# A change to a kernel

A Trainium2 kernel in raw Bass. Each change is traced through the code before it is run; then its result is given, and at the end why.

## The inputs

From the reference program:

~~~python
kernel_name = 'mk_adaln_d2_jaxref_r8_474e20'
~~~

The reference program's inputs, by name, type and shape:

~~~text
L0_attn_hidden_states: float32 [8, 256, 256]
L0_attn_W_DKV_w: float32 [64, 256]
L0_attn_W_DKV_b: float32 [64]
L0_attn_W_UK_w: float32 [2048, 64]
L0_attn_W_UK_b: float32 [2048]
L0_attn_W_UV_w: float32 [2048, 64]
L0_attn_W_UV_b: float32 [2048]
L0_attn_W_KR_w: float32 [64, 128]
L0_attn_W_KR_b: float32 [64]
L0_attn_W_DQ_w: float32 [192, 256]
L0_attn_W_DQ_b: float32 [192]
L0_attn_W_UQ_w: float32 [2048, 192]
L0_attn_W_UQ_b: float32 [2048]
L0_attn_W_QR_w: float32 [64, 128]
L0_attn_W_QR_b: float32 [64]
L0_attn_W_O_w: float32 [256, 2048]
L0_attn_W_O_b: float32 [256]
L0_ffn_router_w: float32 [8, 256]
L0_ffn_gate_w: float32 [8, 688, 256]
L0_ffn_up_w: float32 [8, 688, 256]
L0_ffn_down_w: float32 [8, 256, 688]
L0_c: float32 [8, 256]
L0_wmod: float32 [256, 1536]
L1_attn_Wc: float32 [256, 64]
L1_attn_bc: float32 [64]
L1_attn_Wcq: float32 [64, 256]
L1_attn_bcq: float32 [256]
L1_attn_Wqr: float32 [64, 128]
L1_attn_bqr: float32 [128]
L1_attn_Wckv: float32 [256, 64]
L1_attn_bckv: float32 [64]
L1_attn_Wck: float32 [64, 256]
L1_attn_bck: float32 [256]
L1_attn_Wkr: float32 [256, 128]
L1_attn_bkr: float32 [128]
L1_attn_Wv: float32 [64, 256]
L1_attn_bv: float32 [256]
L1_attn_Wo: float32 [256, 256]
L1_attn_bo: float32 [256]
L1_ffn_gate_w: float32 [256, 8]
L1_ffn_w_gate_up: float32 [8, 256, 1024]
L1_ffn_w_down: float32 [8, 512, 256]
L1_ffn_shared_gate_up: float32 [256, 1024]
L1_ffn_shared_down: float32 [512, 256]
L1_c: float32 [8, 256]
L1_wmod: float32 [256, 1536]
~~~

## The kernel

This version passes the check below. Parts that the changes do not touch are left out, as marked.

~~~python
from contextlib import ExitStack
import numpy as np
import concourse.bass as bass
from concourse import mybir
F32 = mybir.dt.float32
U32 = mybir.dt.uint32
ALU = mybir.AluOpType
ACT = mybir.ActivationFunctionType
AX = mybir.AxisListType.X
P = 128
NBATCH, SEQ, HID = 8, 256, 256
TOK = NBATCH * SEQ
TILES = TOK // P
TPB = SEQ // P
HC = HID // P
NH = 16
QC, KVC, D0 = 192, 64, 128
# ... lines 18 to 22 left out
NE = 8
# ... lines 24 to 26 left out
NSPARSE = (2 * TOK + NE * (P - 1)) // P
EPS = 1e-5
SA, CA, GA, SB, CB, GB = range(6)
CT_SA, CT_CA = 0, 2
class Sems:
    def __init__(self, nc, ctx):
        self.nc, self.all = nc, []
        ctx.callback(self.free)
    def free(self):
        self.nc.clear_and_free_semaphores(self.all)
        self.nc.all_engine_barrier()
    def __call__(self, name):
        self.all.append(self.nc.alloc_semaphore(name))
        return self.all[-1]
class Steps:
    def __init__(self, eng, sem):
        self.eng, self.sem, self.base, self.n = eng, sem, 0, 0
    def start(self, base):
        self.base, self.n = base, 0
    def done(self, ins):
        self.n += 1
        ins.then_inc(self.sem, 1)
        self.eng.wait_ge(self.sem, self.base + self.n)
ROW_STEPS = 6
def row_scales(dve, own, sb, var_ready, root_done):
    var, rstd, t = sb["var"][:], sb["rstd"][:], sb["root"][:]
    for k in range(TILES):
        ins = dve.bn_aggr(sb["mv"][:, k, :], sb["stats"][:, k, :])
    own.done(ins)
    dve.tensor_scalar(var, sb["mv"][:, :, 1], EPS, None, ALU.add).then_inc(var_ready, 1)
    dve.wait_ge(root_done, 1)
    own.done(dve.reciprocal(rstd, t))
    own.done(dve.tensor_tensor(t, rstd, rstd, ALU.mult))
    own.done(dve.tensor_tensor(t, t, var, ALU.mult))
    own.done(dve.tensor_scalar(t, t, -0.5, 1.5, ALU.mult, ALU.add))
    own.done(dve.tensor_tensor(rstd, rstd, t, ALU.mult))
    dve.scalar_tensor_tensor(sb["shift"][:], sb["mv"][:, :, 0], -1.0, rstd, ALU.mult, ALU.mult).then_inc(root_done, 1)
    dve.wait_ge(root_done, 2)
def row_stats(dve, sb, tile):
    return dve.bn_stats(row(sb["stats"], tile), row(sb["x"], tile))
def row_roots(act, sb, var_ready, root_done):
    act.wait_ge(var_ready, 1)
    act.activation(sb["root"][:], sb["var"][:], ACT.Sqrt).then_inc(root_done, 1)
def row(buf, k):
    return buf[:, bass.ds(k, 1), :].rearrange("p o c -> p (o c)")
# ... lines 72 to 157 stand in the diff
        q = lambda n: sems(f"l0_{n}")
        wlat = s("wlat", [P, HC, QC + 2 * KVC])
        blat = s("blat", [P, 3])
        aq = s("aq", [P, 2, NH * KVC])
        aqb = s("aqb", [P, NH // 2])
        wvo = s("wvo", [P, NH // 2, HID])
# ... lines 164 to 169 stand in the diff
            q("scores"), q("max_ready"), q("exp_done"), q("prob_ready"), q("pT_ps"), q("pT_act"), q("pT_dve"), q("ctx_ps"), q("ctx_sb"),
            q("out_ps"), q("out_read"))
        with ExitStack() as pre:
# ... lines 173 to 191 stand in the diff
                    pe.matmul(ps[0:QC - P, 2 + h // 8, cols], wuq[:, h, P:QC], wuk[:, h, :], start=True, stop=True)
# ... lines 193 to 221 stand in the diff
        ckv = s("ckv", [P, 2, 2, SEQ])
        ckvt = s("ckvt", [P, 2, TPB, KVC])
        qT = s("qT", [P, 2, NH // 2, SEQ])
        mx, sums, rinv = s("mx", [P, 2, 4]), s("sums", [P, 2, 4]), s("rinv", [P, 2, 4])
        prob = s("prob", [P, 2, 4, SEQ])
        probT = s("probT", [P, 4, TPB, P])
# ... lines 228 to 233 stand in the diff
        ACT_UNITS, DVE_UNITS = (0, 1, 5, 6, 7), (2, 3, 4)
        def batches(eng, batch):
            batch(0, 0, True, False)
            with eng.Fori(0, NBATCH // 2 - 1) as k:
                batch(2 * k + 1, 1, False, False)
                batch(2 * k + 2, 0, False, False)
            batch(NBATCH - 1, 1, False, True)
        @block.sync
# ... lines 242 to 247 stand in the diff
            def unit(i, u, b):
                if u != 3 and not (isinstance(i, int) and STEPS * i + u == 0):
                    pe.wait_ge(unit_sb, STEPS * i + u)
                if u == 0:
                    pe.wait_ge(xn_ready, i + 1)
                    for t in range(TPB):
                        for c in range(HC):
                            ins = pe.transpose(U[:, c * SEQ + t * P:c * SEQ + (t + 1) * P], xn[:, t, c * P:(c + 1) * P], ident[:])
                elif u == 1:
                    for c in range(HC):
                        pe.matmul(U[:, 0:SEQ], wlat[:, c, 0:P], hT[:, c, :], start=(c == 0), stop=(c == HC - 1))
                    for c in range(HC):
                        ins = pe.matmul(U[0:QC - P, SEQ:2 * SEQ], wlat[:, c, P:QC], hT[:, c, :], start=(c == 0), stop=(c == HC - 1))
                elif u == 2:
                    for c in range(HC):
                        ins = pe.matmul(U[:, 0:SEQ], wlat[:, c, QC:QC + P], hT[:, c, :], start=(c == 0), stop=(c == HC - 1))
                elif u == 3:
                    for t in range(TPB):
                        ins = pe.transpose(U[:, t * KVC:(t + 1) * KVC], ckv[0:KVC, b, 0, t * P:(t + 1) * P], ident[0:KVC, 0:KVC])
# ... lines 267 to 315 left out
            pe.wait_ge(zeroed, 1)
# ... lines 317 to 326 left out
        def _(act):
# ... lines 328 to 347 left out
            def batch(i, b, first, last):
                for st in range(STEPS):
                    n = STEPS * i + st
                    act.wait_ge(pT_ps, n + 1)
                    act.activation(probT[:, 0:2, :, :].rearrange("p h k q -> p (h k q)"), ps[:, 4, :], ACT.Copy).then_inc(pT_act, 1)
# ... lines 353 to 363 left out
        def _(dve):
# ... lines 365 to 382 left out
            def maxima(n, st):
                dve.wait_ge(scores, n + 1)
                own.done(dve.tensor_reduce(mx[:, st % 2, :], S(st).rearrange("p b (h k) -> p (b h) k", h=2), AX, ALU.max))
                dve.tensor_scalar(mx[:, st % 2, :], mx[:, st % 2, :], -SCALE0, None, ALU.mult).then_inc(max_ready, 1)
# ... lines 387 to 395 left out
            def add_bias(tile):
                dve.wait_ge(out_ps, tile + 1)
                dve.tensor_tensor(y[:], O, bo[:], ALU.add).then_inc(out_read, 1)
# ... lines 399 to 404 left out
            def batch(i, b, first, last):
                if not first:
                    own.start(before + per_batch * (i - 1))
                for st in range(STEPS):
# ... lines 409 to 411 left out
                    if st == 0 and not last:
# ... lines 413 to 415 left out
                    if not (last and st == STEPS - 1):
# ... lines 417 to 421 left out
                    if not (last and st + 2 >= STEPS):
                        maxima(n + 2, st)
                    if finished:
                        residual(tile, i if st else i - 1)
                    if not last and st in DVE_UNITS:
                        unit(i + 1, st, 1 - b)
# ... lines 428 to 436 stand in the diff
            maxima(0, 0)
            maxima(1, 1)
            divide(0, 0)
            per_batch = 2 * STEPS + 4
            before = own.n + per_batch - 2
            batches(dve, batch)
            context(STEPS * NBATCH - 1, STEPS - 1)
            add_bias(TILES - 1)
            residual(TILES - 1, NBATCH - 1)
def attention1(nc, io, sb, modd):
    with ExitStack() as ctx:
        s = lambda n, shape: ctx.enter_context(nc.sbuf_tensor(f"l1_{n}", shape, F32))
        sems = Sems(nc, ctx)
        q = lambda n: sems(f"l1_{n}")
        wlat = s("wlat", [P, HC, P])
        blat = s("blat", [P, 1])
# ... lines 453 to 455 left out
        bo = s("bo", [1, HID])
        ones = s("ones", [1, P])
# ... lines 458 to 462 left out
        cT = s("cT", [P, P])
# ... lines 464 to 474 left out
        ps = ctx.enter_context(nc.psum_tensor("l1_ps", [P, 8, 512], F32))
        var_ready, root_done, loaded, own_s, onesd = q("var_ready"), q("root_done"), q("loaded"), q("own"), q("ones")
# ... lines 477 to 481 left out
        block = ctx.enter_context(nc.Block())
        LOADS = 10
        ident = sb["ident"]
# ... lines 485 to 503 left out
        def _(sp):
            for dst, name in ((wlat, "l1_wlat"), (blat, "l1_blat"), (wqkv, "l1_wqkv"), (wkr, "l1_wkr"), (wo, "l1_wo"), (rope, "l1_rope"),
                              (btok, "l1_btok"), (bo, "l1_bo")):
                sp.dma_start(dst[:], io[name]).then_inc(loaded, 16)
            sp.dma_start(ga[:], modd[1:2, :, GA * HID:(GA + 1) * HID].to_broadcast([P, NBATCH, HID])).then_inc(loaded, 16)
            sp.dma_start(sb["modb"][:], modd[1:2, :, SB * HID:(CB + 1) * HID].to_broadcast([P, NBATCH, 2 * HID])).then_inc(loaded, 16)
        @block.tensor
        def _(pe):
            def front(t, u):
# ... lines 513 to 529 left out
                pe.matmul(ps[:, bank + 1, :], cT[:], wqkv[:, 384:896], start=False, stop=True).then_inc(tok_ps, 1)
# ... lines 531 to 546 left out
            pe.wait_ge(loaded, 16 * LOADS)
            pe.wait_ge(onesd, 1)
# ... lines 549 to 552 left out
        def _(act):
            def front(t, u, b):
                act.activation(xn[:], row(sb["x"], t), ACT.Identity, scale=sb["rstd"][:, bass.ds(t, 1)],
                               bias=sb["shift"][:, bass.ds(t, 1)]).then_inc(xn_ready, 1)
# ... lines 557 to 562 left out
                act.activation(cT[:], ps[:, 1, 0:P], ACT.Identity, bias=blat[:]).then_inc(lat_sb, 1)
# ... lines 564 to 572 left out
                act.activation(v[:, bass.ds(t, 1), :, :].rearrange("p o d j -> p j (o d)"), heads(ps[:, bank + 1, 256:512]),
                               ACT.Copy).then_inc(tok_sb, 1)
# ... lines 575 to 577 left out
            def turn(t, u, i, first, left):
# ... lines 579 to 583 left out
                act.activation(oT[:].rearrange("p c q -> p (c q)"), ps[:, 6, 0:HID], ACT.Copy).then_inc(oT_sb, 1)
            act.wait_ge(loaded, 16 * LOADS)
# ... lines 586 to 592 left out
        def _(pool):
            def scores(t, u):
                pool.wait_ge(qk_ready, t + 1)
                if not isinstance(t, int) or t > 1:
                    pool.wait_ge(sc_ready, t - 1)
                score_product(pool, u, NH - POOL_S, NH).then_inc(pool_sprod, 1)
            def turn(t, u, i, first, left):
                pool.wait_ge(p_ready, t + 1)
                value_product(pool, t, u, NH - POOL_V, NH).then_inc(pool_vprod, 1)
                if left >= 2:
                    scores(t + 2, u)
            scores(0, 0)
            scores(1, 1)
            tiles(pool, turn)
        @block.vector
        def _(dve):
            own = Steps(dve, own_s)
            def rotate(t, u):
# ... lines 611 to 617 left out
                dve.tensor_tensor(qk[:, u, :, :, DH:DQK].rearrange("p n h d -> p (n h) d"), rt[:, 0, :, :], rt[:, 1, :, :],
                                  ALU.add).then_inc(qk_ready, 1)
                dve.wait_ge(qk_ready, t + 1)
                score_product(dve, u, 0, NH - POOL_S).then_inc(dve_sprod, 1)
# ... lines 622 to 628 left out
            def probabilities(t, u):
# ... lines 630 to 632 left out
                dve.tensor_tensor(sc[:, u, :, :], sc[:, u, :, :], each(2), ALU.mult).then_inc(p_ready, 1)
            def values(t, u, first):
# ... lines 635 to 639 left out
                dve.tensor_reduce(o[:], vprod[:].rearrange("p i (d j) -> p (i d) j", d=DH), AX, ALU.add).then_inc(o_ready, 1)
            def output(t, b):
                x = row(sb["x"], t)
                dve.wait_ge(out_ps, t + 1)
                dve.tensor_tensor(y[:], ps[:, 7, 0:HID], row(ga, b), ALU.mult).then_inc(out_read, 1)
# ... lines 645 to 660 left out
            dve.memset(ones[:], 1.0).then_inc(onesd, 1)
            dve.wait_ge(loaded, 16 * LOADS)
# ... lines 663 to 670 left out
def mixture(nc, io, sb, modd, l, xs, ys, out):
    F, FC = ((F0, F0C), (F1, F1C))[l]
    ne = NE + l
    nt = NSPARSE
    FP = FC * P
    half = F // 2
    with ExitStack() as ctx:
        s = lambda n, shape, dt=F32: ctx.enter_context(nc.sbuf_tensor(f"m{l}_{n}", shape, dt))
        sems = Sems(nc, ctx)
        q = lambda n: sems(f"m{l}_{n}")
# ... lines 681 to 684 left out
        eid = s("eid", [1, nt], U32)
        w_loaded = q("w_loaded")
        keep = s("keep", [P, TILES, HID]) if l else None
        with ExitStack() as rc:
            t_ = lambda n, shape, dt=F32: rc.enter_context(nc.sbuf_tensor(f"r{l}_{n}", shape, dt))
            part_sems = Sems(nc, rc)
            r = lambda n, part_sems=part_sems: part_sems(f"r{l}_{n}")
# ... lines 692 to 708 left out
            own_s, loaded, h_ready, hT_ps, hT_sb, logits, masks, ranks, diff, e2, pos_ready, sent = (
                r("own"), r("loaded"), r("h_ready"), r("hT_ps"), r("hT_sb"), r("logits"), r("masks"),
                r("ranks"), r("diff"), r("e2"), r("pos_ready"), r("sent"))
            if l:
                xT, sg, gu, aT = t_("xT", [P, 2, HC, P]), t_("sg", [P, F]), t_("gu", [P, 2, F]), t_("aT", [P, FC, P])
                xT_ready, g_ps, u_ps, silu_done, a_ready, aT_ps, aT_sb, y_ps, y_sb = (
# ... lines 715 to 725 left out
            block = rc.enter_context(nc.Block())
            @block.sync
            def _(sp):
                sp.dma_start(wr[:], io[f"l{l}_wr"]).then_inc(loaded, 16)
                sp.dma_start(cst[:, 0:2 * P + 96], io["cst"]).then_inc(loaded, 16)
                if l:
                    sp.dma_start(wg[:, :, NE, :], io["l1_wg"][:, :, NE, :]).then_inc(shared_loaded, 16)
                    sp.dma_start(wu[:, :, NE, :], io["l1_wu"][:, :, NE, :]).then_inc(shared_loaded, 16)
                    sp.dma_start(wd[:, NE * FC:, :], io["l1_wd"][:, NE * FC:, :]).then_inc(shared_loaded, 16)
                sp.dma_start(wd[:, 0:NE * FC, :], io[f"l{l}_wd"][:, 0:NE * FC, :]).then_inc(w_loaded, 16)
                for c in range(HC):
                    sp.dma_start(wg[:, c, 0:NE, :], io[f"l{l}_wg"][:, c, 0:NE, :]).then_inc(w_loaded, 16)
                    sp.dma_start(wu[:, c, 0:NE, :], io[f"l{l}_wu"][:, c, 0:NE, :]).then_inc(w_loaded, 16)
            @block.scalar
            def _(act):
                row_roots(act, sb, var_ready, root_done)
                act.wait_ge(root_done, 2)
                def rows(tile, t):
                    act.activation(xn[:, t, :], row(sb["x"], tile), ACT.Identity, scale=sb["rstd"][:, bass.ds(tile, 1)],
                                   bias=sb["shift"][:, bass.ds(tile, 1)]).then_inc(xn_ready, 1)
                def channels(tile, t):
# ... lines 747 to 749 left out
                    act.activation(hT[:, t, :, :].rearrange("p c q -> p (c q)"), ps[:, t, 0:HID], ACT.Copy).then_inc(hT_sb, 1)
# ... lines 751 to 763 left out
                def xt(t, u):
                    if not isinstance(t, int) or t > 1:
                        act.wait_ge(u_ps, 2 * t - 2)
                    act.activation(xT[:, u, :, :].rearrange("p c q -> p (c q)"), row(keep, t), ACT.Copy).then_inc(xT_ready, 1)
                def silu(t):
                    for n in range(2):
# ... lines 770 to 772 left out
                        act.activation(sg[:, n * half:(n + 1) * half], ps[:, G[n], 0:half], ACT.Silu).then_inc(silu_done, 1)
                def at(t):
                    act.wait_ge(aT_ps, t + 1)
                    act.activation(aT[:].rearrange("p k q -> p (k q)"), ps[:, AT, :], ACT.Copy).then_inc(aT_sb, 1)
# ... lines 777 to 785 left out
            def _(pe):
                pe.wait_ge(loaded, 32)
# ... lines 788 to 804 left out
                def gate_up(t, u):
                    pe.wait_ge(xT_ready, t + 1)
                    for n in range(2):
                        for w, bank, signal in ((wg, G[n], g_ps), (wu, U[n], u_ps)):
                            for c in range(HC):
                                ins = pe.matmul(ps[:, bank, 0:half], xT[:, u, c, :], w[:, c, NE, n * half:(n + 1) * half],
                                                start=(c == 0), stop=(c == HC - 1))
                            ins.then_inc(signal, 1)
# ... lines 813 to 817 left out
                def down(t):
                    pe.wait_ge(aT_sb, t + 1)
                    if not isinstance(t, int) or t > 0:
                        pe.wait_ge(y_sb, t)
                    for k in range(FC):
                        ins = pe.matmul(ps[:, Y, 0:HID], aT[:, k, :], wd[:, NE * FC + k, :], start=(k == 0), stop=(k == FC - 1))
                    ins.then_inc(y_ps, 1)
# ... lines 825 to 828 left out
                def last(t):
# ... lines 830 to 834 left out
            def _(dve):
# ... lines 836 to 838 left out
                with dve.Fori(0, NBATCH) as i:
                    for t in range(TPB):
                        tile = TPB * i + t
                        dve.wait_ge(xn_ready, tile + 1)
                        dve.tensor_tensor(xn[:, t, :], xn[:, t, :], row(sb["modb"], i)[:, HID:2 * HID], ALU.mult).then_inc(scaled, 1)
                        dve.wait_ge(scaled, tile + 1)
                        dve.wait_ge(hT_sb, tile + 1)
                        dve.tensor_tensor(hcur[:, t, :], xn[:, t, :], row(sb["modb"], i)[:, 0:HID], ALU.add).then_inc(h_ready, 1)
                dve.wait_ge(loaded, 32)
# ... lines 848 to 860 left out
                dve.tensor_tensor(v(4), v(2), v(3), ALU.add).then_inc(masks, 1)
# ... lines 862 to 899 left out
                def mul(t, u):
                    for n in range(2):
                        dve.wait_ge(silu_done, 2 * t + n + 1)
                        dve.wait_ge(u_ps, 2 * t + n + 1)
                        dve.tensor_tensor(gu[:, u, n * half:(n + 1) * half], sg[:, n * half:(n + 1) * half], ps[:, U[n], 0:half],
                                          ALU.mult).then_inc(a_ready, 1)
# ... lines 906 to 913 left out
            def _(pool):
                with pool.Fori(0, NBATCH) as i:
                    for t in range(TPB):
                        pool.wait_ge(scaled, TPB * i + t + 1)
                        pool.tensor_tensor(row(h, TPB * i + t), xn[:, t, :], row(sb["modb"], i)[:, 0:HID], ALU.add).then_inc(h_kept, 1)
                pool.wait_ge(h_kept, TILES)
                pool.wait_ge(pos_ready, 1)
                for t in range(TILES):
                    for n in range(2):
                        pool.indirect_dma_start(xs[0:NSPARSE * P, :], bass.IndirectOffsetOnAxis(ap=pos[:, n, t:t + 1], axis=0),
                                                h[:, t, :], None, bounds_check=NSPARSE * P - 1).then_inc(sent, 16)
                pool.wait_ge(sent, 16 * 2 * TILES)
        with ExitStack() as ec:
            t_ = lambda n, shape, dt=F32: ec.enter_context(nc.sbuf_tensor(f"e{l}_{n}", shape, dt))
            part_sems = Sems(nc, ec)
            r = lambda n, part_sems=part_sems: part_sems(f"e{l}_{n}")
# ... lines 930 to 936 left out
            pad_zero, x_loaded, xT_ps, xT_sb, g_ps, u_ps, silu_done, a_ready, aT_ps, aT_act, aT_dve, y_ps, y_sb, y_st = (
                r("pad_zero"), [r("x_loaded0"), r("x_loaded1")], r("xT_ps"), r("xT_sb"), r("g_ps"), r("u_ps"), r("silu"), r("a_ready"), r("aT_ps"),
                r("aT_act"), r("aT_dve"), r("y_ps"), r("y_sb"), [r("y_st0"), r("y_st1")])
            block = ec.enter_context(nc.Block())
# ... lines 941 to 943 left out
            def _(sp):
                def load(j, u):
                    src = xs[bass.ds(j * P, P), :]
                    sp.dma_start(xin[:, u, :], src).then_inc(x_loaded[u], 16)
                load(0, 0)
                load(1, 1)
                with sp.Fori(0, (nt - 1) // 2) as i:
                    for u in (0, 1):
                        sp.wait_ge(xT_ps, 2 * i + u + 1)
                        load(2 * i + u + 2, u)
                        sp.wait_ge(y_sb, 2 * i + u + 2)
                        sp.dma_start(ys[bass.ds((2 * i + u) * P, P), :], yo[:, u, :]).then_inc(y_st[u], 16)
                sp.wait_ge(y_sb, nt + 1)
                sp.dma_start(ys[(nt - 1) * P:nt * P, :], yo[:, 0, :]).then_inc(y_st[0], 16)
                sp.wait_ge(y_st[0], 16 * ((nt + 1) // 2))
                sp.wait_ge(y_st[1], 16 * ((nt - 1) // 2))
                sp.wait_ge(x_loaded[1], 16 * ((nt + 1) // 2))
            @block.tensor
            def _(pe):
                def rows(j, u, loads):
                    pe.wait_ge(x_loaded[u], loads)
                    pe.wait_ge(xT_sb, j + 1)
# ... lines 966 to 973 stand in the diff
                            for c in range(HC):
                                ins = pe.matmul(ps[:, bank, 0:half], xT[:, u, c, :],
                                                w[:, c, bass.ds(ej, 1), n * half:(n + 1) * half].rearrange("p o f -> p (o f)"),
                                                start=(c == 0), stop=(c == HC - 1))
                            ins.then_inc(signal, 1)
                def turn(j, u):
                    pe.wait_ge(a_ready, 2 * j + 4)
# ... lines 981 to 988 stand in the diff
                    pe.wait_ge(y_sb, j + 1)
                    for k in range(FC):
                        ins = pe.matmul(ps[:, 7, 0:HID], aT[:, k, :], wd[:, bass.ds(ej * FC + k, 1), :].rearrange("p o c -> p (o c)"),
                                        start=(k == 0), stop=(k == FC - 1))
                    ins.then_inc(y_ps, 1)
# ... lines 994 to 1012 stand in the diff
                    act.wait_ge(xT_ps, j + 1)
                    act.activation(xT[:, u, :, :].rearrange("p c q -> p (c q)"), ps[:, 6, 0:HID], ACT.Copy).then_inc(xT_sb, 1)
                def silu(j, u):
                    for n in range(2):
                        act.wait_ge(g_ps, 2 * j + n + 1)
                        act.wait_ge(a_ready, 2 * j + n + 1)
                        act.activation(sg[:, n * half:(n + 1) * half], ps[:, n, 0:half], ACT.Silu).then_inc(silu_done, 1)
                def at(j):
                    act.wait_ge(aT_ps, j + 1)
                    act.activation(aT[:, 0:NA, :].rearrange("p k q -> p (k q)"), ps[:, 4, 0:NA * P], ACT.Copy).then_inc(aT_act, 1)
                xt(0, 0)
                silu(0, 0)
                xt(1, 1)
                with act.Fori(0, (nt - 1) // 2) as i:
                    at(2 * i)
                    silu(2 * i + 1, 1)
                    xt(2 * i + 2, 0)
                    at(2 * i + 1)
                    silu(2 * i + 2, 0)
                    xt(2 * i + 3, 1)
                at(nt - 1)
            @block.vector
            def _(dve):
# ... lines 1036 to 1040 left out
                def mul(j, u):
                    for n in range(2):
                        dve.wait_ge(silu_done, 2 * j + n + 1)
                        dve.wait_ge(u_ps, 2 * j + n + 1)
                        dve.tensor_tensor(a[:, u, n * half:(n + 1) * half], sg[:, n * half:(n + 1) * half], ps[:, 2 + n, 0:half],
                                          ALU.mult).then_inc(a_ready, 1)
# ... lines 1047 to 1071 left out
        with ExitStack() as fc:
            t_ = lambda n, shape, dt=F32: fc.enter_context(nc.sbuf_tensor(f"c{l}_{n}", shape, dt))
            part_sems = Sems(nc, fc)
            r = lambda n, part_sems=part_sems: part_sems(f"c{l}_{n}")
# ... lines 1076 to 1079 left out
            gb_loaded, x_new, own_s, out_st = r("gb_loaded"), r("x_new"), r("own"), r("out_st")
            block = fc.enter_context(nc.Block())
            @block.sync
            def _(sp):
                sp.dma_start(gb[:], modd[l:l + 1, :, GB * HID:(GB + 1) * HID].to_broadcast([P, NBATCH, HID])).then_inc(gb_loaded, 16)
                if l:
                    for t in range(0, TILES, 2):
                        sp.wait_ge(x_new, t + 2)
                        sp.dma_start(out[t * P:(t + 2) * P, :].rearrange("(t p) c -> p t c", p=P), sb["x"][:, t:t + 2, :]).then_inc(out_st, 16)
                    sp.wait_ge(out_st, 16 * TILES // 2)
            @block.gpsimd
            def _(pool):
                for t in range(TILES):
                    if t >= 4:
                        pool.wait_ge(x_new, t - 3)
                    for n in range(2):
                        pool.indirect_dma_start(g[:, t % 4, n, :], None, ys[0:NSPARSE * P, :],
                                                bass.IndirectOffsetOnAxis(ap=pos[:, n, t:t + 1], axis=0),
                                                bounds_check=NSPARSE * P - 1).then_inc(got[t % 4], 16)
            @block.vector
            def _(dve):
                own = Steps(dve, own_s)
                dve.wait_ge(gb_loaded, 16)
                for t in range(TILES):
                    k = t % 4
                    dve.wait_ge(got[k], 32 * (t // 4 + 1))
                    acc = tmp[:, t % 2, :]
                    own.done(dve.tensor_scalar(acc, g[:, k, 0, :], prob[:, 0, t:t + 1], None, ALU.mult))
                    own.done(dve.scalar_tensor_tensor(acc, g[:, k, 1, :], prob[:, 1, t:t + 1], acc, ALU.mult, ALU.add))
                    if l:
                        own.done(dve.tensor_tensor(acc, acc, keep[:, t, :], ALU.add))
                    own.done(dve.tensor_tensor(acc, acc, gb[:, t // TPB, :], ALU.mult))
                    dve.tensor_tensor(sb["x"][:, t, :], sb["x"][:, t, :], acc, ALU.add).then_inc(x_new, 1)
                    if l == 0:
                        dve.wait_ge(x_new, t + 1)
                        row_stats(dve, sb, t)
def program(nc, io, out):
    with ExitStack() as ctx:
        sb = {
            "x": ctx.enter_context(nc.sbuf_tensor("x_tok", [P, TILES, HID], F32)),
            "ident": ctx.enter_context(nc.sbuf_tensor("ident_sb", [P, P], F32)),
            "stats": ctx.enter_context(nc.sbuf_tensor("row_stats", [P, TILES, 6], F32)),
            "mv": ctx.enter_context(nc.sbuf_tensor("row_mv", [P, TILES, 2], F32)),
            "var": ctx.enter_context(nc.sbuf_tensor("row_var", [P, TILES], F32)),
            "root": ctx.enter_context(nc.sbuf_tensor("row_root", [P, TILES], F32)),
            "rstd": ctx.enter_context(nc.sbuf_tensor("row_rstd", [P, TILES], F32)),
            "shift": ctx.enter_context(nc.sbuf_tensor("row_shift", [P, TILES], F32)),
            "modb": ctx.enter_context(nc.sbuf_tensor("mixture_mod", [P, NBATCH, 2 * HID], F32)),
            "modT": ctx.enter_context(nc.sbuf_tensor("modT", [P, 2, 4, NBATCH], F32)),
        }
# ... lines 1130 to 1137 stand in the diff
def layout(i):
    f = np.float32
    a = {k: np.asarray(v) for k, v in i.items()}
    o = {}
    o["x"] = a["L0_attn_hidden_states"].reshape(TOK, HID)
    chunks = lambda w: np.ascontiguousarray(w.reshape(-1, P, w.shape[1]).transpose(1, 0, 2))
    o["cT"] = np.ascontiguousarray(np.stack([chunks(a[f"L{l}_c"].T) for l in range(2)], 1))
    o["wmod"] = np.ascontiguousarray(np.stack([chunks(a[f"L{l}_wmod"]) for l in range(2)], 1))
    o["ident"] = np.eye(P, dtype=f)
    cst = np.zeros((P, 2 * P + 96), f)
    cst[:, 0:P] = np.triu(np.ones((P, P), f), 1)
    cst[:, P:2 * P] = 1.0
    cst[:, 2 * P:2 * P + NE] = np.arange(NE, 0, -1)
    cst[:, 2 * P + 16:2 * P + 32] = np.arange(TILES) * P
    cst[:, 2 * P + 32:2 * P + 32 + NSPARSE] = np.arange(NSPARSE)
    o["cst"] = cst
    heads = lambda w: np.ascontiguousarray(w.reshape(NH, D0, -1).transpose(1, 0, 2))
    o["l0_wuq"], o["l0_wuk"], o["l0_wuv"] = (heads(a[f"L0_attn_W_{k}_w"]) for k in ("UQ", "UK", "UV"))
# ... lines 1156 to 1193 left out
def kernel(**inputs):
# ... lines 1195 to 1198 left out
    io = {k: nc.dram_tensor(f"in_{k}", v.shape, F32, kind="ExternalInput").ap() for k, v in arrays.items()}
# ... lines 1200 to 1203 left out
~~~

## The check

Each version is built for the chip and then run in the instruction-level simulator with its race detector on. The run must end, and the outputs must be finite and agree with the reference within bounds. A version can fail by a data race, a semaphore race, a deadlock, NaN or inf, wrong values, a read of memory that it has not written, or a refusal by the build. The simulator fills memory that was never written with NaN and refuses most reads of bytes that still belong to an earlier tile.

## Change 1, to the kernel above

~~~diff
--- before.py
+++ after.py
@@ -72,86 +72,8 @@
 def normalise(dve, sb, tile, xn):
     return dve.tensor_scalar(xn, sb["x"][:, bass.ds(tile, 1), :].rearrange("p o c -> p (o c)"),
                              sb["mv"][:, bass.ds(tile, 1), 0], sb["rstd"][:, bass.ds(tile, 1)], ALU.subtract, ALU.mult)
-def setup(nc, io, sb, modd, xs_dram):
-    with ExitStack() as ctx:
-        cT = ctx.enter_context(nc.sbuf_tensor("cT", [P, 2, HC, NBATCH], F32))
-        wmod = ctx.enter_context(nc.sbuf_tensor("wmod", [P, 2, HC, 6 * HID], F32))
-        mod = ctx.enter_context(nc.sbuf_tensor("mod", [NBATCH, 2, 6 * HID], F32))
-        zero = ctx.enter_context(nc.sbuf_tensor("zero", [P, 4 * HID], F32))
-        ps = ctx.enter_context(nc.psum_tensor("mod_ps", [P, 8, 512], F32))
-        sem = Sems(nc, ctx)
-        loaded, ident_loaded, zeroed, cleared = sem("su_loaded"), sem("su_ident"), sem("su_zeroed"), sem("su_cleared")
-        silu_done, mod_ps_done, mod_rows, mod_cols_ps, mod_cols, stored, own_s = (
-            sem("su_silu"), sem("su_mod_ps"), sem("su_mod_rows"), sem("su_cols_ps"), sem("su_cols"), sem("su_stored"), sem("su_own"))
-        block = ctx.enter_context(nc.Block())
-        @block.sync
-        def _(sp):
-            sp.dma_start(cT[:], io["cT"]).then_inc(loaded, 16)
-            sp.dma_start(wmod[:], io["wmod"]).then_inc(loaded, 16)
-            sp.dma_start(sb["ident"][:], io["ident"]).then_inc(ident_loaded, 16)
-            sp.dma_start(sb["x"][:], io["x"].rearrange("(t p) c -> p t c", p=P)).then_inc(ident_loaded, 16)
-            sp.wait_ge(zeroed, 1)
-            for l in range(2):
-                v = xs_dram[l][0:(NSPARSE + 1) * P, :].rearrange("(n p r) c -> n p (r c)", p=P, r=4)
-                for n in range((NSPARSE + 1) // 4):
-                    sp.dma_start(v[n], zero[:]).then_inc(cleared, 16)
-            sp.wait_ge(mod_rows, 1)
-            sp.dma_start(modd.rearrange("l b n -> b l n"), mod[:]).then_inc(stored, 16)
-            sp.wait_ge(cleared, 16 * 2 * ((NSPARSE + 1) // 4))
-            sp.wait_ge(stored, 16)
-            sp.wait_ge(ident_loaded, 32)
-        @block.gpsimd
-        def _(pool):
-            pool.memset(zero[:], 0.0).then_inc(zeroed, 1)
-        @block.scalar
-        def _(act):
-            act.wait_ge(loaded, 32)
-            act.activation(cT[:], cT[:], ACT.Silu).then_inc(silu_done, 1)
-        @block.tensor
-        def _(pe):
-            pe.wait_ge(silu_done, 1)
-            for l in range(2):
-                for n in range(3):
-                    for c in range(HC):
-                        last = pe.matmul(ps[0:NBATCH, 3 * l + n, :], cT[:, l, c, :], wmod[:, l, c, n * 512:(n + 1) * 512],
-                                         start=(c == 0), stop=(c == HC - 1))
-            last.then_inc(mod_ps_done, 1)
-            pe.wait_ge(ident_loaded, 32)
-            pe.wait_ge(mod_rows, 1)
-            for l in range(2):
-                for j in range(4):
-                    src = mod[:, l, j * P:(j + 1) * P]
-                    last = pe.transpose(ps[:, 6, (l * 4 + j) * NBATCH:(l * 4 + j + 1) * NBATCH], src, sb["ident"][0:NBATCH, 0:NBATCH])
-            last.then_inc(mod_cols_ps, 1)
-        @block.vector
-        def _(dve):
-            own = Steps(dve, own_s)
-            dve.wait_ge(ident_loaded, 32)
-            for k in range(TILES):
-                row_stats(dve, sb, k)
-            dve.wait_ge(mod_ps_done, 1)
-            for l in range(2):
-                own.done(dve.tensor_copy(mod[:, l, :].rearrange("p (n c) -> p n c", n=3), ps[0:NBATCH, 3 * l:3 * l + 3, :]))
-            for l in range(2):
-                for k in (CA, CB):
-                    v = mod[:, l, k * HID:(k + 1) * HID]
-                    own.done(dve.tensor_scalar(v, v, 1.0, None, ALU.add))
-                for k in (GA, GB):
-                    v = mod[:, l, k * HID:(k + 1) * HID]
-                    s = ps[0:NBATCH, 7, 0:HID]
-                    own.done(dve.tensor_scalar(s, v, 0.0, 2.0, ALU.is_ge, ALU.mult))
-                    own.done(dve.scalar_tensor_tensor(v, v, -1.0, v, ALU.mult, ALU.max))
-                    own.done(dve.tensor_scalar(v, v, 0.25, None, ALU.max))
-                    ins = dve.scalar_tensor_tensor(v, s, -1.0, v, ALU.add, ALU.mult)
-                    if (l, k) == (1, GB):
-                        ins.then_inc(mod_rows, 1)
-                    else:
-                        own.done(ins)
-            dve.wait_ge(mod_cols_ps, 1)
-            dve.tensor_copy(sb["modT"][:].rearrange("p l j b -> p (l j b)"), ps[:, 6, 0:2 * 4 * NBATCH]).then_inc(mod_cols, 1)
-            dve.wait_ge(mod_cols, 1)
 STEPS = 8
-def attention0(nc, io, sb, modd):
+def attention0(nc, io, sb, modd, xs_dram):
     with ExitStack() as ctx:
         s = lambda n, shape: ctx.enter_context(nc.sbuf_tensor(f"l0_{n}", shape, F32))
         sems = Sems(nc, ctx)
@@ -164,6 +86,7 @@
         bo = s("bo", [P, HID])
         ps = ctx.enter_context(nc.psum_tensor("l0_ps", [P, 8, 512], F32))
         ident = sb["ident"]
+        cleared = q("cleared")
         var_ready, root_done, own_s, zeroed, ga_loaded, xn_ready, unit_ps, unit_sb = (
             q("var_ready"), q("root_done"), q("own"), q("zeroed"), q("ga_loaded"), q("xn_ready"), q("unit_ps"), q("unit_sb"))
         scores, max_ready, exp_done, prob_ready, pT_ps, pT_act, pT_dve, ctx_ps, ctx_sb, out_ps, out_read = (
@@ -173,19 +96,51 @@
             t = lambda n, shape: pre.enter_context(nc.sbuf_tensor(f"l0_{n}", shape, F32))
             pre_sems = Sems(nc, pre)
             r = lambda n: pre_sems(f"l0_{n}")
+            cT, wmod = t("cT", [P, 2, HC, NBATCH]), t("wmod", [P, 2, HC, 6 * HID])
+            mod, sign = t("mod", [NBATCH, 2, 6 * HID]), t("sign", [NBATCH, HID])
             wuq, wuk, wuv, woT = t("wuq", [P, NH, QC]), t("wuk", [P, NH, KVC]), t("wuv", [P, NH, KVC]), t("woT", [P, NH, HID])
             bup, bo_row, ones = t("bup", [P, 2, NH]), t("bo_row", [1, 2, HID]), t("ones", [1, P])
-            loaded, onesd, fold_ps, fold_sb, bias_row, bias_ps = r("pw_loaded"), r("pw_ones"), r("fold_ps"), r("fold_sb"), r("bias_row"), r("bias_ps")
+            c_loaded, wmod_loaded, qk_loaded, vo_loaded, rest_loaded = (
+                r("c_loaded"), r("wmod_loaded"), r("qk_loaded"), r("vo_loaded"), r("rest_loaded"))
+            silu_done, mod_ps, mod_sb, mod_rows, cols_ps, stored, pre_own = (
+                r("silu_done"), r("mod_ps"), r("mod_sb"), r("mod_rows"), r("cols_ps"), r("stored"), r("pre_own"))
+            onesd, fold_ps, fold_sb, bias_row, bias_ps = r("ones_set"), r("fold_ps"), r("fold_sb"), r("bias_row"), r("bias_ps")
             block = pre.enter_context(nc.Block())
             @block.sync
             def _(sp):
-                for dst, name in ((wuq, "l0_wuq"), (wuk, "l0_wuk"), (wuv, "l0_wuv"), (woT, "l0_woT"), (bup, "l0_bup"),
-                                  (wlat, "l0_wlat"), (blat, "l0_blat")):
-                    sp.dma_start(dst[:], io[name]).then_inc(loaded, 16)
-                sp.dma_start(bo_row[:, 0, :], io["l0_bo"]).then_inc(loaded, 16)
+                sp.dma_start(cT[:], io["cT"]).then_inc(c_loaded, 16)
+                for l in range(2):
+                    sp.dma_start(wmod[:, l], io["wmod"][:, l]).then_inc(wmod_loaded, 16)
+                for dst, name in ((wuk, "l0_wuk"), (wuq, "l0_wuq"), (bup, "l0_bup")):
+                    sp.dma_start(dst[:], io[name]).then_inc(qk_loaded, 16)
+                for dst, name in ((wuv, "l0_wuv"), (woT, "l0_woT")):
+                    sp.dma_start(dst[:], io[name]).then_inc(vo_loaded, 16)
+                sp.dma_start(sb["ident"][:], io["ident"]).then_inc(rest_loaded, 16)
+                sp.dma_start(sb["x"][:], io["x"].rearrange("(t p) c -> p t c", p=P)).then_inc(rest_loaded, 16)
+                sp.dma_start(wlat[:], io["l0_wlat"]).then_inc(rest_loaded, 16)
+                sp.dma_start(blat[:], io["l0_blat"]).then_inc(rest_loaded, 16)
+                sp.dma_start(bo_row[:, 0, :], io["l0_bo"]).then_inc(rest_loaded, 16)
+                sp.wait_ge(mod_rows, 1)
+                sp.dma_start(modd.rearrange("l b n -> b l n"), mod[:]).then_inc(stored, 16)
+                sp.wait_ge(stored, 16)
+            @block.scalar
+            def _(act):
+                act.wait_ge(c_loaded, 16)
+                act.activation(cT[:], cT[:], ACT.Silu).then_inc(silu_done, 1)
+                act.wait_ge(mod_ps, 2)
+                act.activation(mod[:, 1, :].rearrange("p (n c) -> p n c", n=3), ps[0:NBATCH, 3:6, :], ACT.Copy).then_inc(mod_sb, 1)
             @block.tensor
             def _(pe):
-                pe.wait_ge(loaded, 16 * 8)
+                pe.wait_ge(silu_done, 1)
+                for l in range(2):
+                    pe.wait_ge(wmod_loaded, 16 * (l + 1))
+                    for n in range(3):
+                        for c in range(HC):
+                            last = pe.matmul(ps[0:NBATCH, 3 * l + n, :], cT[:, l, c, :], wmod[:, l, c, n * 512:(n + 1) * 512],
+                                             start=(c == 0), stop=(c == HC - 1))
+                    last.then_inc(mod_ps, 1)
+                pe.wait_ge(qk_loaded, 48)
+                pe.wait_ge(mod_sb, 2)
                 for h in range(NH):
                     cols = slice((h % 8) * KVC, (h % 8 + 1) * KVC)
                     pe.matmul(ps[:, h // 8, cols], wuq[:, h, 0:P], wuk[:, h, :], start=True, stop=True)
@@ -193,29 +148,61 @@
                     r0 = (h % 2) * KVC
                     ins = pe.matmul(ps[r0:r0 + KVC, 4, h // 2:h // 2 + 1], wuk[:, h, :], bup[:, 0, h:h + 1], start=True, stop=True)
                 ins.then_inc(fold_ps, 1)
+                pe.wait_ge(vo_loaded, 32)
+                for h in range(NH):
+                    ins = pe.matmul(ps[0:1, 5, 0:HID], bup[:, 1, h:h + 1], woT[:, h, :], start=(h == 0), stop=(h == NH - 1))
+                ins.then_inc(fold_ps, 1)
+                pe.wait_ge(rest_loaded, 80)
+                pe.wait_ge(mod_rows, 1)
+                for l in range(2):
+                    for j in range(4):
+                        ins = pe.transpose(ps[:, 6, (l * 4 + j) * NBATCH:(l * 4 + j + 1) * NBATCH], mod[:, l, j * P:(j + 1) * P],
+                                           sb["ident"][0:NBATCH, 0:NBATCH])
+                ins.then_inc(cols_ps, 1)
                 pe.wait_ge(fold_sb, 1)
                 for h in range(NH):
                     r0, c0 = (h % 2) * KVC, (h // 2 % 2) * HID
-                    pe.matmul(ps[r0:r0 + KVC, h // 4, c0:c0 + HID], wuv[:, h, :], woT[:, h, :], start=True, stop=True)
-                for h in range(NH):
-                    ins = pe.matmul(ps[0:1, 5, 0:HID], bup[:, 1, h:h + 1], woT[:, h, :], start=(h == 0), stop=(h == NH - 1))
+                    ins = pe.matmul(ps[r0:r0 + KVC, h // 4, c0:c0 + HID], wuv[:, h, :], woT[:, h, :], start=True, stop=True)
                 ins.then_inc(fold_ps, 1)
                 pe.wait_ge(bias_row, 1)
-                pe.matmul(ps[:, 6, 0:HID], ones[:], bo_row[:, 1, :], start=True, stop=True).then_inc(bias_ps, 1)
+                pe.matmul(ps[:, 7, 0:HID], ones[:], bo_row[:, 1, :], start=True, stop=True).then_inc(bias_ps, 1)
             @block.vector
             def _(dve):
+                own = Steps(dve, pre_own)
                 dve.memset(ones[:], 1.0).then_inc(onesd, 1)
+                dve.wait_ge(mod_ps, 1)
+                dve.tensor_copy(mod[:, 0, :].rearrange("p (n c) -> p n c", n=3), ps[0:NBATCH, 0:3, :]).then_inc(mod_sb, 1)
+                dve.wait_ge(mod_sb, 2)
+                for l in range(2):
+                    for k in (CA, CB):
+                        v = mod[:, l, k * HID:(k + 1) * HID]
+                        own.done(dve.tensor_scalar(v, v, 1.0, None, ALU.add))
+                    for k in (GA, GB):
+                        v = mod[:, l, k * HID:(k + 1) * HID]
+                        dve.tensor_scalar(sign[:], v, 0.0, 2.0, ALU.is_ge, ALU.mult)
+                        own.done(dve.scalar_tensor_tensor(v, v, -1.0, v, ALU.mult, ALU.max))
+                        own.done(dve.tensor_scalar(v, v, 0.25, None, ALU.max))
+                        ins = dve.scalar_tensor_tensor(v, sign[:], -1.0, v, ALU.add, ALU.mult)
+                        if (l, k) == (1, GB):
+                            ins.then_inc(mod_rows, 1)
+                        else:
+                            own.done(ins)
                 dve.wait_ge(fold_ps, 1)
                 dve.tensor_copy(aq[:, 0, :].rearrange("p (b c) -> p b c", b=2), ps[:, 0:2, :])
                 dve.tensor_copy(aqb[:], ps[:, 4, 0:NH // 2])
                 dve.tensor_copy(aq[0:QC - P, 1, :].rearrange("p (b c) -> p b c", b=2), ps[0:QC - P, 2:4, :]).then_inc(fold_sb, 1)
+                dve.wait_ge(onesd, 1)
+                dve.wait_ge(rest_loaded, 80)
                 dve.wait_ge(fold_ps, 2)
+                dve.tensor_tensor(bo_row[:, 1, :], ps[0:1, 5, 0:HID], bo_row[:, 0, :], ALU.add).then_inc(bias_row, 1)
+                for k in range(TILES):
+                    row_stats(dve, sb, k)
+                dve.wait_ge(cols_ps, 1)
+                dve.tensor_copy(sb["modT"][:].rearrange("p l j b -> p (l j b)"), ps[:, 6, 0:2 * 4 * NBATCH])
+                dve.wait_ge(fold_ps, 3)
                 dve.tensor_copy(wvo[:].rearrange("p (b h) c -> p b (h c)", b=4), ps[:, 0:4, :])
-                dve.wait_ge(onesd, 1)
-                dve.wait_ge(loaded, 16 * 8)
-                dve.tensor_tensor(bo_row[:, 1, :], ps[0:1, 5, 0:HID], bo_row[:, 0, :], ALU.add).then_inc(bias_row, 1)
                 dve.wait_ge(bias_ps, 1)
-                dve.tensor_copy(bo[:], ps[:, 6, 0:HID])
+                dve.tensor_copy(bo[:], ps[:, 7, 0:HID])
         hT = s("hT", [P, HC, SEQ])
         xn = s("xn", [P, TPB, HID])
         cq = s("cq", [P, 2, SEQ])
@@ -228,6 +215,7 @@
         ctxT = s("ctxT", [P, 2, NH // 2 * P])
         ga = s("ga", [P, NBATCH, HID])
         y = s("y", [P, HID])
+        zero = s("zero", [P, 4 * HID])
         S = lambda st: ps[:, 2 * (st % 2):2 * (st % 2) + 2, :]
         C, O, U = ps[:, 6, 0:2 * P], ps[:, 6, 2 * P:2 * P + HID], ps[:, 7, :]
         block = ctx.enter_context(nc.Block())
@@ -242,6 +230,12 @@
         def _(sp):
             sp.dma_start(ga[:], modd[0:1, :, GA * HID:(GA + 1) * HID].to_broadcast([P, NBATCH, HID])).then_inc(ga_loaded, 16)
             sp.dma_start(sb["modb"][:], modd[0:1, :, SB * HID:(CB + 1) * HID].to_broadcast([P, NBATCH, 2 * HID])).then_inc(ga_loaded, 16)
+            sp.wait_ge(zeroed, 2)
+            for l in range(2):
+                lists = xs_dram[l].rearrange("(n p r) c -> n p (r c)", p=P, r=4)
+                for n in range((NSPARSE + 1) // 4):
+                    sp.dma_start(lists[n], zero[:]).then_inc(cleared, 16)
+            sp.wait_ge(cleared, 16 * 2 * ((NSPARSE + 1) // 4))
             sp.wait_ge(ga_loaded, 32)
         @block.tensor
         def _(pe):
@@ -428,9 +422,10 @@
                 if not first:
                     assert last or own.n == per_batch, own.n
             dve.memset(ckv[:], 0.0).then_inc(zeroed, 1)
+            dve.memset(zero[:], 0.0).then_inc(zeroed, 1)
             row_scales(dve, own, sb, var_ready, root_done)
             dve.wait_ge(ga_loaded, 32)
-            dve.wait_ge(zeroed, 1)
+            dve.wait_ge(zeroed, 2)
             rows(0)
             for u in DVE_UNITS:
                 unit(0, u, 0)
@@ -966,8 +961,9 @@
                     for c in range(HC):
                         ins = pe.transpose(ps[:, 6, c * P:(c + 1) * P], xin[:, u, c * P:(c + 1) * P], sb["ident"][:])
                     ins.then_inc(xT_ps, 1)
-                def gate_up(j, u):
-                    ej = pe.value_load(eid[0:1, bass.ds(j, 1)], min_val=0, max_val=ne - 1)
+                def expert(j):
+                    return pe.value_load(eid[0:1, bass.ds(j, 1)], min_val=0, max_val=NE - 1)
+                def gate_up(j, u, ej):
                     pe.wait_ge(xT_sb, j + 2)
                     for n in range(2):
                         for w, bank, signal in ((wg, n, g_ps), (wu, 2 + n, u_ps)):
@@ -981,8 +977,7 @@
                     for k in range(FC):
                         ins = pe.transpose(ps[:, 4 + k // 4, (k % 4) * P:(k % 4 + 1) * P], a[:, u, k * P:(k + 1) * P], sb["ident"][:])
                     ins.then_inc(aT_ps, 1)
-                def down(j, u):
-                    ej = pe.value_load(eid[0:1, bass.ds(j, 1)], min_val=0, max_val=ne - 1)
+                def down(j, ej):
                     pe.wait_ge(aT_act, j + 1)
                     if FC > 4:
                         pe.wait_ge(aT_dve, j + 1)
@@ -994,19 +989,20 @@
                 pe.wait_ge(w_loaded, 16 * (1 + 2 * HC))
                 pe.wait_ge(pad_zero, 1)
                 rows(0, 0, 16)
-                gate_up(0, 0)
+                gate_up(0, 0, expert(0))
                 rows(1, 1, 16)
                 with pe.Fori(0, (nt - 1) // 2) as i:
                     turn(2 * i, 0)
-                    gate_up(2 * i + 1, 1)
+                    middle = expert(2 * i + 1)
+                    gate_up(2 * i + 1, 1, middle)
                     rows(2 * i + 2, 0, 16 * i + 32)
-                    down(2 * i, 0)
+                    down(2 * i, expert(2 * i))
                     turn(2 * i + 1, 1)
-                    gate_up(2 * i + 2, 0)
+                    gate_up(2 * i + 2, 0, expert(2 * i + 2))
                     rows(2 * i + 3, 1, 16 * i + 32)
-                    down(2 * i + 1, 1)
+                    down(2 * i + 1, middle)
                 turn(nt - 1, 0)
-                down(nt - 1, 0)
+                down(nt - 1, expert(nt - 1))
             @block.scalar
             def _(act):
                 def xt(j, u):
@@ -1130,8 +1126,7 @@
         modd = nc.dram_tensor("mod_rows", [2, NBATCH, 6 * HID], F32, kind="Internal").ap()
         xs = [nc.dram_tensor(f"xs{l}", [(NSPARSE + 1) * P, HID], F32, kind="Internal").ap() for l in range(2)]
         ys = [nc.dram_tensor(f"ys{l}", [NSPARSE * P, HID], F32, kind="Internal").ap() for l in range(2)]
-        setup(nc, io, sb, modd, xs)
-        attention0(nc, io, sb, modd)
+        attention0(nc, io, sb, modd, xs)
         mixture(nc, io, sb, modd, 0, xs[0], ys[0], None)
         attention1(nc, io, sb, modd)
         mixture(nc, io, sb, modd, 1, xs[1], ys[1], out)
~~~

### Trace

1. Hunks in order.
   - `setup` is deleted, with its block, its semaphores and the DRAM clearing; `attention0` gains `xs_dram`.
   - New semaphore `cleared`.
   - The `pre` block gains `cT`, `wmod`, `mod`, `sign`, split load semaphores, an ACT section, the modulation matmuls (banks 0 to 5) and the column transposes (bank 6). The bias broadcast moves to bank 7.
   - The second block gains `zero` [P, 1024], a second increment of `zeroed`, and 20 clearing DMAs.
   - `mixture`: `expert(j)` is hoisted out of `gate_up` and `down`, and `middle` is shared by both. The bound becomes `NE - 1`.
   - `program`: the call to `setup` goes.

2. Space. The `pre` tensors in bytes per partition: cT 128, wmod 24576, mod 12288, sign 1024, wuq 12288, wuk 4096, wuv 4096, woT 16384, bup 128, bo_row 2048, ones 512, in all 77568. The resident `sb` tensors take about 34 KB and the printed layer weights about 20 KB. That is far below 208 KiB.

3. Who writes what the removed block wrote? `ident` and `x` come under `rest_loaded`, five DMAs, 80. PE waits 80 before the transposes; DVE waits 80 before `row_stats`. `modT` is copied after `cols_ps`. `modd` is stored after `mod_rows`, and SP waits `stored` 16 before the block ends. `xs` is cleared in the second block, and `cleared` 320 is awaited there, before `mixture` scatters. All producers are present.

4. Loads ahead of the modulation matmuls. SP issues `cT` on `c_loaded`, then for l = 0, 1 `sp.dma_start(wmod[:, l], io["wmod"][:, l]).then_inc(wmod_loaded, 16)` with no wait between them. PE runs `pe.wait_ge(wmod_loaded, 16 * (l + 1))`.
   - Trip l = 0 waits for 16; trip l = 1 waits for 32.
   - Can the wait for 16 be met by anything but the first DMA? Each transfer spans 128 partitions, so k = 16, and each engine posts a +1 when its own share lands. Engines 0 to 7 might finish both transfers (8 + 8 = 16) while engines 8 to 15 still write `wmod[:, 0]`.
   - The Trainium skill's DMA page describes exactly this: with two DMAs in flight on one semaphore, a wait for the first multiple can pass before the first DMA has landed. Queue order does not help, because completion is not FIFO per issuing engine.
   - Does another wait close it? `silu_done` follows `c_loaded`, which covers only `cT`. Nothing else precedes the first matmul on `wmod[:, 0, c, ...]`. The wait stays open to increments of either DMA.

5. Are the other load counts total counts? `qk_loaded` has three DMAs and is awaited at 48; `vo_loaded` two, at 32; `rest_loaded` five, at 80; `ga_loaded` two, at 32; `cleared` 20, at 320. `c_loaded` and `stored` have one each. Among the load semaphores of `attention0`, only `wmod_loaded` is awaited at a partial count. The old code awaited `loaded` at its full 32 before the Silu.

6. PSUM in the modulation part. PE increments `mod_ps` to 1 after banks 0 to 2 and to 2 after banks 3 to 5. DVE waits 1 and reads banks 0 to 2 while PE writes 3 to 5, which are different banks. ACT waits 2 and reads 3 to 5. PE waits `mod_sb` 2 before the fold matmuls rewrite banks 0 to 4. The two increments of `mod_sb` come from ACT and DVE, but both waits ask for the full 2, so their order does not matter.

7. PSUM in the fold part. After `fold_ps` 1 DVE reads banks 0, 1, 4, 2, 3 while PE writes bank 5 and then bank 6. PE waits `fold_sb` 1 before rewriting banks 0 to 3. DVE reads bank 5 after `fold_ps` 2; bank 6 after `cols_ps`; banks 0 to 3 after `fold_ps` 3; bank 7 after `bias_ps`. No shared bank is met.

8. Is there a cycle? PE's `mod_rows` wait needs DVE's sign work, which needs only `mod_sb` 2. DVE then waits `fold_ps` 1 and 2, which PE reaches before its `mod_rows` wait. PE's `bias_row` wait needs DVE past `fold_ps` 2, while DVE's `fold_ps` 3 wait comes after `bias_row`. No cycle exists.

9. `sign` on DVE: it is written without an increment, followed by two `own.done` operations, then read. DVE is strict FIFO, and the waits on later completions cover the earlier write. The next write of `sign` follows `own.done(ins)` of its reader. `ones` is written by DVE, which waits `onesd` before incrementing `bias_row`, and that increment frees PE's read.

10. `zeroed` in the second block: DVE's memsets of `ckv` and then `zero` post 1 and 2 in queue order. PE's wait for 1 needs `ckv`; SP's wait for 2 needs `zero`. Both increments belong to one in-order engine, unlike step 4's DMAs. The clearing shapes: NSPARSE = (4096 + 1016) // 128 = 39, so 40 * 128 = 5120 rows = 10 * 128 * 4, and n runs 0 to 9. The whole list is covered.

11. Expert values. First trip: `middle` is expert 1, used by `gate_up(1)` and `down(1)`; `down(0)` loads expert 0 anew. A middle trip, i = 9: `middle` is 19 and serves `gate_up(19)` and `down(19)`, while 18 and 20 load separately. Last trip, i = 18: `middle` is 37, `gate_up(38)` loads 38, and `down(38)` after the loop loads 38. `wg` slot NE is the shared expert, used in the routing block by constant index. The lines that fill `eid` are left out; for l = 0 the bound equals the old one.

12. Weighing. Layout, banks, clearing and expert indices hold. The one open place is PE's wait for 16 on `wmod_loaded`, with two unordered DMAs incrementing that semaphore. It stands in the first block, ahead of everything downstream. Stale weights would be a consequence, but the ambiguous wait itself is what a race detector should report first. The forecast is a semaphore race.

Verdict before the run: it fails with a semaphore race (chance of passing: 10 in 100).

### Result

The version failed with a semaphore race.

~~~text
SemaphoreRace: PE (I-78) waits for semaphore $121 l0_wmod_loaded >= 16, which can be met by SP (I-53) (incremented it to 16) and also by SP (I-54) (incremented it to 32): on hardware the wait may pass after either.
~~~

## Trying a fix

Step 4 found this fault. The message's semaphore $121, l0_wmod_loaded, is awaited by PE (I-78) at 16 while SP (I-53) and SP (I-54), the two wmod DMAs, both feed it. A repair can give each wmod slice its own count, so that both loads can stay in flight.

~~~diff
--- before.py
+++ after.py
@@ -102,5 +102,5 @@
             bup, bo_row, ones = t("bup", [P, 2, NH]), t("bo_row", [1, 2, HID]), t("ones", [1, P])
             c_loaded, wmod_loaded, qk_loaded, vo_loaded, rest_loaded = (
-                r("c_loaded"), r("wmod_loaded"), r("qk_loaded"), r("vo_loaded"), r("rest_loaded"))
+                r("c_loaded"), [r("wmod_loaded0"), r("wmod_loaded1")], r("qk_loaded"), r("vo_loaded"), r("rest_loaded"))
             silu_done, mod_ps, mod_sb, mod_rows, cols_ps, stored, pre_own = (
                 r("silu_done"), r("mod_ps"), r("mod_sb"), r("mod_rows"), r("cols_ps"), r("stored"), r("pre_own"))
@@ -111,5 +111,5 @@
                 sp.dma_start(cT[:], io["cT"]).then_inc(c_loaded, 16)
                 for l in range(2):
-                    sp.dma_start(wmod[:, l], io["wmod"][:, l]).then_inc(wmod_loaded, 16)
+                    sp.dma_start(wmod[:, l], io["wmod"][:, l]).then_inc(wmod_loaded[l], 16)
                 for dst, name in ((wuk, "l0_wuk"), (wuq, "l0_wuq"), (bup, "l0_bup")):
                     sp.dma_start(dst[:], io[name]).then_inc(qk_loaded, 16)
@@ -134,5 +134,5 @@
                 pe.wait_ge(silu_done, 1)
                 for l in range(2):
-                    pe.wait_ge(wmod_loaded, 16 * (l + 1))
+                    pe.wait_ge(wmod_loaded[l], 16)
                     for n in range(3):
                         for c in range(HC):
~~~

Each of the two semaphores now receives 16 from one DMA, and PE waits for that full 16 before it reads the matching slice of wmod. The patch adds one semaphore, freed with the pre block, and no memory. The other load waits of `attention0` ask for full totals. A fault hidden so far could still lie in the PSUM handovers or in the shared register middle, but the printed order of both holds. A pass is likely. Chance of passing: 85 in 100.

The patched version passed the check.

The pass confirms that one semaphore per `wmod` slice closes the race and that no second fault shows in the simulator; the patched version was not run on a chip. The patch cures the fault. It keeps both loads in flight and lets PE start on layer 0 before layer 1 has landed, and gives up only one more semaphore.

## Why change 1 failed

The deciding rule comes from the message and from the Trainium skill's DMA page: a DMA's increments come from engines that finish independently, so two DMAs in flight may fill one count together. The removed `setup` loaded `wmod` in one DMA, and PE reached it through `silu_done`, which followed ACT's wait for `loaded` at its full 32.

A chip would be exposed too: by that page PE could read weights of layer 0 that have not landed. That outcome was not run.

The trace in hindsight. Step 4 decided it, with the partial wait and with `silu_done`, which does not cover `wmod`. Step 5 rightly singled out `wmod_loaded` as the only one of the new load semaphores awaited below its total; 48, 32, 80 and 320 recount correctly. The sums of 77568 bytes, 39 tiles and 5120 rows also hold.

The patched version changes only the semaphores that count the `wmod` loads, their increments and their waits. Its pass fits steps 6 to 10 on banks, cycles, `sign`, `zeroed` and clearing. Step 11 did not have the lines that fill `eid`, which are left out; the pass shows that in the simulator the expert indices stay usable under the new bound.

To carry over. When a change splits one load into several DMAs so that compute can start on the first, check each wait below the semaphore's final total: if a later DMA on the same semaphore may already be in flight, issued with no wait for the first, that wait does not show that the first has landed.
